# A change to a kernel

A Trainium2 kernel in raw Bass. Each change is traced through the code before it is run; then its result is given, and at the end why.

## The inputs

From the reference program:

~~~python
kernel_name = 'mk_gps_d2_gnn_r8_7fe35a'
~~~

The reference program's inputs, by name, type and shape:

~~~text
x: float32 [6250, 256]
src: int32 [100000]
dst: int32 [100000]
L0_gnn_w11: float32 [256, 256]
L0_gnn_b11: float32 [256]
L0_gnn_w12: float32 [256, 256]
L0_gnn_b12: float32 [256]
L0_gnn_w21: float32 [256, 256]
L0_gnn_b21: float32 [256]
L0_gnn_w22: float32 [256, 256]
L0_gnn_b22: float32 [256]
L0_mix_wq: float32 [256, 256]
L0_mix_wk: float32 [256, 256]
L0_mix_wv: float32 [256, 256]
L0_mix_wo: float32 [256, 256]
L0_mix_bo: float32 [256]
L0_mix_ln_k_g: float32 [64]
L0_mix_ln_k_b: float32 [64]
L0_mix_ln_v_g: float32 [64]
L0_mix_ln_v_b: float32 [64]
L0_ffn_weight: float32 [256, 256]
L0_ffn_bias: float32 [256]
L1_gnn_W: float32 [256, 64]
L1_gnn_Wl: float32 [4, 64]
L1_gnn_Wr: float32 [4, 64]
L1_gnn_b: float32 [64]
L1_mix_w_norm1: float32 [256]
L1_mix_w_qkv: float32 [256, 768]
L1_mix_w_out: float32 [256, 256]
L1_mix_b_out: float32 [256]
L1_mix_w_norm2: float32 [256]
L1_ffn_gamma: float32 [256]
L1_ffn_beta: float32 [256]
L1_ffn_Wr: float32 [256, 8]
L1_ffn_br: float32 [8]
L1_ffn_W1: float32 [8, 256, 512]
L1_ffn_b1: float32 [8, 512]
L1_ffn_W2: float32 [8, 512, 256]
L1_ffn_b2: float32 [8, 256]
~~~

## The kernel

This version passes the check below. Parts that the changes do not touch are left out, as marked.

~~~python
from contextlib import ExitStack
import concourse.bass as bass
from concourse import mybir
P = 128
N, D = 6250, 256
E = 100000
EDGE_ROOM = (E + 2 * P - 1) // P * P
TILES = (N + P - 1) // P
TAIL = N - (TILES - 1) * P
NPAD = TILES * P
LANES = 125
COLS = E // LANES
# ... lines 13 to 22 left out
RING = 8
# ... lines 24 to 30 left out
class Stage:
# ... lines 32 to 46 left out
    def sems(self, name, n=2):
        return [self.sem(f"{name}{k}") for k in range(n)]
# ... lines 49 to 89 left out
def cols(t, start, width):
    return t[:, bass.ds(start, width)]
def bins_of_round(nc, m, engine, r):
    return nc.values_load_multi_w_load_instructions(m.bin_row[0:1, bass.ds(r * RING, RING)], engines=(engine,),
# ... lines 94 to 97 left out
def stage_load(nc, m):
    with Stage(nc, "load") as st:
# ... lines 100 to 114 left out
        def _(sp):
# ... lines 116 to 134 left out
            for half in range(2):
                lo = 64 * half
# ... lines 137 to 219 left out
def stage_stats(nc, m, name, eps, with_rms=False):
    with Stage(nc, name) as st:
# ... lines 222 to 226 left out
        def _(v):
            flat = parts[:, :, :].rearrange("p i s -> p (i s)")
            with v.Fori(0, TILES // 7) as q:
                for k in range(7):
                    nc.vector.bn_stats(flat[:, bass.ds(q * 42 + k * 6, 6)], cols(m.X, q * (7 * D) + k * D, D))
# ... lines 232 to 266 left out
def stage_norm(nc, m):
    with Stage(nc, "norm") as st:
# ... lines 269 to 273 left out
        out_rx, out_xt = st.sems("out_rx"), st.sems("out_xt")
# ... lines 275 to 314 left out
        def _(sp):
            def tile(i, s, rows):
                sp.wait_ge(rx_made, i + 1)
                held(sp, ts)
                sp.dma_start(m.relu_xn_table[bass.ds(i * P, P), :], rx[s][:, :]).then_inc(out_rx[s], 16)
                sp.wait_ge(xt_made, i + 1)
                held(sp, ts)
                sp.dma_start(m.xnT[bass.ds(i * P, P), :], xt[s][:, :]).then_inc(out_xt[s], 16)
# ... lines 323 to 326 left out
class KeyValueSums:
# ... lines 328 to 338 left out
    def sp_load(self, sp, turns, i):
# ... lines 340 to 342 left out
        sp.dma_start(self.xt[:, :], self.m.xnT[bass.ds(i * P, P), :]).then_inc(self.xt_in, 16)
# ... lines 344 to 613 left out
        self.oh_made, self.before, self.counted, self.after = (
            st.sem(s) for s in ("oh_made", "before", "counted", "after"))
# ... lines 616 to 648 left out
class Scatter:
    def __init__(self, nc, m, st, which):
        self.nc, self.m, self.which = nc, m, which
        self.idx, self.pay = st.sb("lanes_idx", [LANES, 2, 8], I32), st.sb("lanes_pay", [LANES, 2, 8], I32)
        self.copied, self.sent, self.turns = st.sem("copied"), st.sems("sent"), st.sem("turns_sc")
    def columns(self, pool, first, count):
        def batch(c, s):
# ... lines 656 to 662 left out
            for k in range(8):
                pool.indirect_dma_start(self.m.edges[self.which].rearrange("(e a) -> e a", a=1),
                                        bass.IndirectOffsetOnAxis(ap=self.idx[:, s, k:k + 1], axis=0),
# ... lines 666 to 677 left out
                ranking.dve_one_hot(v, t_v, 0, 0)
                def chunk(c, s):
                    ranking.dve_read(v, t_v, c)
                    ranking.dve_rank(v, c, s)
                    if not (isinstance(c, int) and c == COLS // CH - 1):
                        ranking.dve_one_hot(v, t_v, c + 1, 1 - s)
                chunk(0, 0)
                chunk(1, 1)
                with v.Fori(1, COLS // CH // 2 - 1) as q:
                    chunk(q * 2, 0)
                    chunk(q * 2 + 1, 1)
                chunk(COLS // CH - 2, 0)
                chunk(COLS // CH - 1, 1)
                nc.vector.tensor_copy(m.rank_i[:, :], m.key[:, :]).then_inc(ranked, 1)
        @block.tensor
        def _(pe):
            with pe.If(pe.value_load(m.unsorted[0:1, 0:1], min_val=0, max_val=1) != 0):
                ranking.pe_begin(pe, t_t)
                def chunk(c, s):
                    ranking.pe_rest(pe, t_t, c, s)
                    if not (isinstance(c, int) and c == COLS // CH - 1):
                        ranking.pe_lanes_above(pe, t_t, c + 1, 1 - s)
                chunk(0, 0)
                chunk(1, 1)
                with pe.Fori(1, COLS // CH // 2 - 1) as q:
                    chunk(q * 2, 0)
                    chunk(q * 2 + 1, 1)
                chunk(COLS // CH - 2, 0)
                chunk(COLS // CH - 1, 1)
                ranking.pe_end()
        @block.gpsimd
        def _(pool):
            with pool.If(pool.value_load(m.unsorted[0:1, 0:1], min_val=0, max_val=1) != 0):
                pool.wait_ge(ranked, 1)
                scatter.columns(pool, 0, COLS)
def stage_slots(nc, m, which):
    with Stage(nc, f"slots{which}") as st:
        raw = st.sb("raw", [P, SC, P], I32)
        part = st.sb("part", [P, SC, P], I32)
        loc, nbr = st.sb("loc", [P, SC, P]), st.sb("nbr", [P, SC, P])
        bin_f2 = st.sb("bin_f2", [P, SC])
        pt = [st.ps(f"pt{k}") for k in range(4)]
        sorted_in, slots_ready, turned, bin_in = (st.sem(s) for s in ("sorted_in", "slots_ready", "turned", "bin_in"))
        block = st.block()
        @block.gpsimd
        def _(pool):
            for c in range(SC):
                pool.indirect_dma_start(raw[:, c, :], None, m.edges[which].rearrange("(r c) -> r c", c=P),
                                        bass.IndirectOffsetOnAxis(ap=m.off_i[:, c:c + 1], axis=1)).then_inc(sorted_in, 16)
            pool.wait_ge(sorted_in, 16 * SC)
        @block.sync
        def _(sp):
            sp.dma_start(m.bin_row[:, :], m.bin_dram[which].rearrange("(a c) -> a c", a=1)).then_inc(bin_in, 16)
            sp.wait_ge(bin_in, 16)
        @block.vector
        def _(v):
            nc.vector.tensor_scalar(bin_f2[:, :], m.bin_f[:, :], -float(P), None, ALU.mult)
            v.wait_ge(sorted_in, 16 * SC)
            shift, keep = (ALU.logical_shift_right, BITS), (ALU.bitwise_and, NOWHERE)
            own, other = (keep, shift) if which == 0 else (shift, keep)
            nc.vector.tensor_scalar(part[:, :, :], raw[:, :, :], own[1], None, own[0])
            v.drain()
            nc.vector.tensor_copy(loc[:, :, :], part[:, :, :])
            v.drain()
            nc.vector.tensor_scalar(part[:, :, :], raw[:, :, :], other[1], None, other[0])
            for c in range(SC):
                nc.vector.tensor_scalar(loc[:, c, :], loc[:, c, :], bin_f2[:, c:c + 1], None, ALU.add)
            v.drain()
            nc.vector.tensor_copy(nbr[:, :, :], part[:, :, :])
            v.drain().then_inc(slots_ready, 1)
            v.wait_ge(turned, 1)
            for k, t in enumerate((m.LOC, m.GI)):
                nc.vector.tensor_copy(t[:, 0:512], pt[2 * k][:, :])
                nc.vector.tensor_copy(t[:, 512:SC * P], pt[2 * k + 1][:, 0:SC * P - 512])
        @block.tensor
        def _(pe):
            pe.wait_ge(slots_ready, 1)
            for k, t in enumerate((loc, nbr)):
                for c in range(SC):
                    nc.tensor.transpose(pt[2 * k + c // 4][:, (c % 4) * P:(c % 4 + 1) * P], t[:, c, :], m.ident[:, :])
# ... lines 758 to 770 stand in the diff
        block = st.block()
        ROUNDS, CHUNKS = SLOT_TILES // RING, COLS // CH
        def in_rounds(eng, body):
            def four(q, ranked=True, keyed=4):
                for h in range(DEEP):
                    r = q * DEEP + h
                    body(r, h, r if rank_sources and ranked else None,
                         q * 2 + h // 2 if sum_keys and h < keyed else None)
            beside = CHUNKS // DEEP if rank_sources else TILES // 2
            four(0)
            with eng.Fori(1, beside - 1 if rank_sources else beside) as q:
                four(q)
            if rank_sources:
                four(beside - 1)
            else:
                four(beside, keyed=2)
                beside += 1
            if beside < ROUNDS // DEEP - 1:
                with eng.Fori(beside, ROUNDS // DEEP - 1) as q:
                    four(q, False, 0)
# ... lines 791 to 797 stand in the diff
                h = r % DEEP
                if r >= DEEP:
# ... lines 800 to 807 stand in the diff
                if not (isinstance(r, int) and r == ROUNDS - 1):
                    one_hots(r + 1, 1 - h % 2)
                if tile is not None and h % 2 == 0:
                    kv.act_square(act, ta, tile)
                if tile is not None and h % 2 == 1:
                    kv.act_root(act, ta, tile)
            def one_hots(r, h):
                if reused(r):
                    act.wait_ge(summed, (r - 1) * RING)
                    held(act, ta)
                for k in range(RING):
                    nc.scalar.activation(S[:, h, k, :], m.iota_row[:, :], ACT.Square, bias=cols(m.LOC, r * RING + k, 1), scale=-1.0)
                act.drain()
                half = S[:, h, :, :].rearrange("p k n -> p (k n)")
                nc.scalar.activation(half, half, ACT.Relu, bias=m.ones[:, 0:1], scale=-1.0).then_inc(s_made, 1)
            one_hots(0, 0)
            in_rounds(act, ahead)
        if sum_keys:
            @block.sync
            def _(sp):
                in_twos(sp, TILES - 1, lambda i, s: kv.sp_load(sp, ts, i))
                kv.sp_load(sp, ts, TILES - 1)
                sp.wait_ge(kv.xt_in, TILES * 16)
        @block.vector
        def _(v):
            def tile(r, h, chunk, keys):
                if chunk is not None:
                    ranking.dve_read(v, tv, r)
                    if not last_chunk(r):
                        ranking.dve_one_hot(v, tv, r + 1, 1 - h % 2)
                if keys is not None and h % 2 == 0 and not (isinstance(keys, int) and keys == 0):
                    kv.dve_norm(v, tv, keys - 1)
                starts = [v.snap(b * AW) for b in bins_of_round(nc, m, DVE, r)]
                for k in range(RING):
                    v.drain()
                    v.wait_ge(summed, r * RING + k + 1)
                    acc = cols(m.ACC, starts[k], D)
                    nc.vector.tensor_tensor(acc, acc, ps[k % NB][:, 0:D], ALU.add).then_inc(added, 1)
                if keys is not None and h % 2 == 1:
                    kv.dve_center(v, tv, keys)
                if chunk is not None:
                    ranking.dve_rank(v, r, h % 2)
            if sum_keys:
                nc.vector.memset(kv.vn[:, :, :], 1.0)
            if rank_sources:
                ranking.dve_one_hot(v, tv, 0, 0)
            in_rounds(v, tile)
            if sum_keys:
                kv.dve_norm(v, tv, TILES - 1)
                kv.dve_end(v)
            if rank_sources:
                nc.vector.tensor_copy(m.rank_i[:, :], m.key[:, :])
# ... lines 860 to 866 stand in the diff
                    if k % 2 == 0 and (k >= NB or not (isinstance(r, int) and r == 0)):
                        pe.wait_ge(added, r * RING + k - 2)
                        held(pe, tt)
                    nc.tensor.matmul(ps[k % NB][:, 0:D], S[:, h % 2, k, :], msg[:, h * RING + k, :], start=True,
                                     stop=True).then_inc(summed, 1)
                if keys is not None and h % 2 == 0:
                    if not (isinstance(keys, int) and keys == 0):
                        kv.pe_sums(pe, tt, keys - 1)
                    kv.pe_project(pe, tt, keys)
                if chunk is not None:
                    ranking.pe_rest(pe, tt, r, h % 2)
                if chunk is not None and not last_chunk(r):
                    ranking.pe_lanes_above(pe, tt, r + 1, 1 - h % 2)
            if rank_sources:
                ranking.pe_begin(pe, tt)
            if sum_keys:
                kv.pe_begin()
            in_rounds(pe, sums)
            if rank_sources:
                ranking.pe_end()
            if sum_keys:
                kv.pe_sums(pe, tt, TILES - 1)
                kv.pe_end()
def stage_mlp(nc, m, name, w1, b1, w2, b2, last, columns):
    with Stage(nc, name) as st:
        two = lambda n, w: [st.sb(f"{n}{s}", [P, w]) for s in range(2)]
        mw1p = st.sb("mw1p", [P, 2])
        late = st.sem("late")
        hs, ht, h1, a, b, xt = two("hs", D), two("ht", D), two("h1", D), two("a", D), two("b", D), two("xt", D)
        pt, ph, po = ([st.ps(f"{n}{s}") for s in range(2)] for n in ("pt", "ph", "po"))
        scatter = Scatter(nc, m, st, 1)
        taken, turned, ht_made, h1_ps, h1_made, out_ps, out_made = (
            st.sem(n) for n in ("taken", "turned", "ht_made", "h1_ps", "h1_made", "out_ps", "out_made"))
        stored, xt_in = st.sems("stored"), st.sems("xt_in")
        tv, ta, tt, tp, ts = (st.sem(n) for n in ("turns_v", "turns_a", "turns_t", "turns_p", "turns_s"))
        block = st.block()
        @block.scalar
        def _(act):
            def first(i, s):
                if reused(i):
                    act.wait_ge(turned, i - 1)
                    held(act, ta)
                nc.scalar.copy(hs[s][:, :], cols(m.ACC, i * AW, D)).then_inc(taken, 1)
            def tile(i, s, rows):
                if isinstance(i, int) and i == 0:
                    first(0, 0)
                if not (isinstance(i, int) and i == TILES - 1):
                    first(i + 1, 1 - s)
                act.wait_ge(turned, i + 1)
                if reused(i):
                    act.wait_ge(h1_ps, i - 1)
                held(act, ta)
                nc.scalar.copy(ht[s][:, :], pt[s][:, 0:D]).then_inc(ht_made, 1)
                act.wait_ge(h1_ps, i + 1)
                if reused(i):
                    act.wait_ge(out_ps, i - 1)
                held(act, ta)
                for c in range(2):
                    nc.scalar.activation(h1[s][:, c * P:c * P + P], ph[s][:, c * P:c * P + P], ACT.Relu, bias=b1[:, c:c + 1])
                act.drain().then_inc(h1_made, 1)
            over_tiles(act, tile)
        @block.tensor
        def _(pe):
            def turn(i, s):
                pe.wait_ge(taken, i + 1)
                if reused(i):
                    pe.wait_ge(ht_made, i - 1)
                held(pe, tt)
                for c in range(2):
                    tr = nc.tensor.transpose(pt[s][:, c * P:c * P + P], hs[s][:, c * P:c * P + P], m.ident[:, :])
                tr.then_inc(turned, 1)
            def second(i, s):
                pe.wait_ge(h1_made, i + 1)
                if reused(i):
                    pe.wait_ge(out_made, i - 1)
                if last:
                    pe.wait_ge(xt_in[s], dma_count(i, s))
                held(pe, tt)
                if last:
                    for c in range(2):
# ... lines 947 to 998 left out
        def _(sp):
# ... lines 1000 to 1006 left out
            def store(i, s, rows):
                sp.wait_ge(out_made, i + 1)
                held(sp, ts)
                sp.dma_start(m.conv1_table[bass.ds(i * P, P), :], a[s][:, :]).then_inc(stored[s], 16)
            def load(i, s, rows):
# ... lines 1012 to 1014 left out
                sp.dma_start(xt[s][:, :], m.xnT[bass.ds(i * P, P), :]).then_inc(xt_in[s], 16)
# ... lines 1016 to 1086 left out
def stage_attn_kv(nc, m, columns):
    W2 = P + 1
    with Stage(nc, "akv") as st:
# ... lines 1090 to 1099 left out
        out_xt, out_g = st.sems("out_xt"), st.sems("out_g")
# ... lines 1101 to 1214 left out
        def _(sp):
            def tile(i, s, rows):
                sp.wait_ge(xt_made, i + 1)
                held(sp, ts)
                sp.dma_start(m.xrT[bass.ds(i * P, P), :], xt[s][:, :]).then_inc(out_xt[s], 16)
                sp.wait_ge(g_made, i + 1)
                held(sp, ts)
                sp.dma_start(m.attn_table[bass.ds(i * P, P), :], g[s][:, 0:GW]).then_inc(out_g[s], 16)
# ... lines 1223 to 1226 left out
def stage_attn_q(nc, m, columns):
    with Stage(nc, "aq") as st:
# ... lines 1229 to 1237 left out
        xt_in = st.sems("xt_in")
# ... lines 1239 to 1242 left out
        def _(sp):
            def load(i, s, rows):
# ... lines 1245 to 1247 left out
                sp.dma_start(xt[s][:, :], m.xrT[bass.ds(i * P, P), :]).then_inc(xt_in[s], 16)
# ... lines 1249 to 1367 left out
def stage_attn_add(nc, m):
    with Stage(nc, "aadd") as st:
# ... lines 1370 to 1375 left out
        def _(v):
            with v.Fori(0, TILES // 7) as q:
                for k in range(7):
                    nc.vector.bn_stats(parts[:, bass.ds(q * 42 + k * 6, 6)], cols(m.ACC, q * (7 * AW) + k * AW, D))
# ... lines 1380 to 1405 left out
def stage_gat(nc, m):
    with Stage(nc, "gat") as st:
        DEEP = 4
        msg = st.sb("msg", [P, DEEP * RING, GW])
        SB = st.sb("SB", [P, DEEP, RING, P], BF16)
        S = st.sb("S", [P, 2, RING, P])
        ST = st.sb("ST", [P, 2, RING, P], BF16)
        M = st.sb("M", [P, DEEP * RING, AW])
# ... lines 1414 to 1418 left out
        NB = 4
        ps = [st.ps(f"ps{k}") for k in range(NB)]
        got = st.sems("got", DEEP)
# ... lines 1422 to 1428 left out
        def staggered(eng, step):
            for r in range(-DEEP, DEEP):
                step(r, r % DEEP)
            with eng.Fori(1, ROUNDS // DEEP - 1) as q:
                for h in range(DEEP):
                    step(q * DEEP + h, h)
            for r in range(ROUNDS - DEEP, ROUNDS):
                step(r, r % DEEP)
        there = lambda r: not isinstance(r, int) or 0 <= r < ROUNDS
        later = lambda r, n: not isinstance(r, int) or r >= n
        ahead = lambda h, n: (h + n) % DEEP
        def landed(r, h):
            return (r - h) * (16 * RING // DEEP) + 16 * RING
        def bank_of(h, k):
            return ps[k % NB][:, 0:AW]
        @block.gpsimd
        def _(pool):
            for r in range(ROUNDS):
                h = r % DEEP
                if r >= DEEP:
                    pool.wait_ge(m_made, r - DEEP + 1)
                for k in range(RING):
                    t = r * RING + k
                    pool.indirect_dma_start(msg[:, h * RING + k, :], None, m.attn_table,
                                            bass.IndirectOffsetOnAxis(ap=m.GI[:, t:t + 1], axis=0)).then_inc(got[h], 16)
        @block.scalar
        def _(act):
            def one_hots(r, h):
                if later(r, DEEP):
                    act.wait_ge(turned, r - DEEP + 1)
# ... lines 1459 to 1463 left out
            def step(r, h):
# ... lines 1465 to 1479 left out
                if there(r + 2):
                    act.wait_ge(lk_made, r + 3)
                    if later(r + 2, DEEP):
# ... lines 1483 to 1488 left out
        def _(pe):
            pe.wait_ge(el_cut, 1)
            def sums(r, h, k, bank):
# ... lines 1492 to 1495 left out
                if later(r, 1) or k >= NB:
                    pe.wait_ge(added, t - NB + 1)
                held(pe, tt)
                nc.tensor.matmul(bank, S[:, h % 2, k, :], M[:, h * RING + k, :], start=True, stop=True).then_inc(summed, 1)
            def step(r, h):
                g, half = ahead(h, 3), (h + 3) % 2
# ... lines 1502 to 1513 left out
                if there(r + 3):
# ... lines 1515 to 1518 left out
                    for j in range(RING):
                        mm = nc.tensor.matmul(pel[half][:, j * 12:j * 12 + 12], ST[:, half, j, :],
# ... lines 1521 to 1528 left out
        def _(v):
# ... lines 1530 to 1547 left out
            def step(r, h):
                if there(r):
                    starts = [v.snap(b * AW) for b in bins_of_round(nc, m, DVE, r)]
                if there(r + 2):
                    g, half = ahead(h, 2), h % 2
                    z = zz[:, half, :, :]
                    v.wait_ge(el_made, r + 3)
                    v.wait_ge(got[g], landed(r + 2, g))
# ... lines 1556 to 1558 left out
                    nc.vector.tensor_reduce(z, pel[half][:, 0:12 * RING].rearrange("p (k c q) -> p k q c", c=3, q=4),
# ... lines 1560 to 1568 left out
                if there(r + 2):
                    v.wait_ge(z_made, r * 2 + 6)
                    held(v, tv)
                    nc.vector.scalar_tensor_tensor(out=lk[:, half, :, :], in0=z, scalar=0.2, in1=z,
# ... lines 1573 to 1631 left out
def stage_router(nc, m):
    with Stage(nc, "router") as st:
# ... lines 1634 to 1638 left out
        out_xm, zero_out = st.sems("out_xm"), st.sem("zero_out")
# ... lines 1640 to 1701 left out
        def _(sp):
# ... lines 1703 to 1706 left out
            def tile(i, s, n):
                sp.wait_ge(xm_made, i + 1)
                held(sp, ts)
                sp.dma_start(m.xm[bass.ds(i * P, P), :], xm[s][:, :]).then_inc(out_xm[s], 16)
# ... lines 1711 to 1819 left out
def stage_dispatch(nc, m):
    with Stage(nc, "dispatch") as st:
        xm = [st.sb(f"xm{s}", [P, D]) for s in range(4)]
        at = [st.sb(f"at{s}", [P, 2], I32) for s in range(4)]
        xm_in, at_made, sent, w_in = st.sems("xm_in", 4), st.sem("at_made"), st.sems("sent", 4), st.sem("w_in")
# ... lines 1825 to 1827 left out
        def _(sp):
            def load(i, s, rows):
# ... lines 1830 to 1832 left out
                sp.dma_start(xm[s][:, :], m.xm[bass.ds(i * P, P), :]).then_inc(xm_in[s], 16)
# ... lines 1834 to 1855 left out
        def _(pool):
            def tile(i, s, rows):
# ... lines 1858 to 1860 left out
                for k in range(2):
                    pool.indirect_dma_start(m.expert_in, bass.IndirectOffsetOnAxis(ap=at[s][0:rows, k:k + 1], axis=0),
# ... lines 1863 to 1866 left out
def stage_experts(nc, m):
    with Stage(nc, "experts") as st:
# ... lines 1869 to 1871 left out
        x_in, turned, xt_made, h_ps, hb_made, hg_made, h_turned, ht_made, y_ps, y_made, stored = (
            st.sems("x_in"), *(st.sem(n) for n in ("turned", "xt_made", "h_ps", "hb_made", "hg_made", "h_turned",
                                                   "ht_made", "y_ps", "y_made")), st.sems("stored"))
# ... lines 1875 to 1877 left out
        def experts_of(engine, t):
            lo, n = (t, 1) if first(t) else (t - 1, 2)
            e = nc.values_load_multi_w_load_instructions(m.exp_row[0:1, bass.ds(lo, n)], engines=(engine,), min_val=0,
# ... lines 1881 to 1884 left out
        def _(sp):
            def store(t, s):
                sp.wait_ge(y_made, t + 1)
                held(sp, ts)
                sp.dma_start(m.expert_out[bass.ds(t * P, P), :], y[s][:, :]).then_inc(stored[s], 16)
            def tile(t, s):
# ... lines 1891 to 1893 left out
                sp.dma_start(xe[s][:, :], m.expert_in[bass.ds(t * P, P), :]).then_inc(x_in[s], 16)
# ... lines 1895 to 1986 left out
def stage_combine(nc, m):
    with Stage(nc, "combine") as st:
        y1, y2, o = ([st.sb(f"{n}{s}", [P, D]) for s in range(4)] for n in ("y1", "y2", "o"))
        at = [st.sb(f"at{s}", [P, 2], I32) for s in range(4)]
        at_made, got, out_made, stored = st.sem("at_made"), st.sems("got", 4), st.sem("out_made"), st.sems("stored", 4)
# ... lines 1992 to 2004 left out
        def _(pool):
            def tile(i, s, rows):
# ... lines 2007 to 2010 left out
                for k, y in enumerate((y1, y2)):
                    pool.indirect_dma_start(y[s][0:rows, :], None, m.expert_out,
                                            bass.IndirectOffsetOnAxis(ap=at[s][0:rows, k:k + 1], axis=0)).then_inc(got[s], 16)
            over_tiles_by_four(pool, tile)
        @block.vector
        def _(v):
            def tile(i, s, rows):
                v.wait_ge(got[s], 2 * dma_count_of_four(i, s))
# ... lines 2019 to 2021 left out
                x = m.X[0:rows, bass.ds(i * D, D)]
                nc.vector.scalar_tensor_tensor(out=y1[s][0:rows, :], in0=y1[s][0:rows, :], scalar=m.gate[0:rows, 0, bass.ds(i, 1)],
                                               in1=x, op0=ALU.mult, op1=ALU.add)
                v.drain()
                nc.vector.scalar_tensor_tensor(out=o[s][0:rows, :], in0=y2[s][0:rows, :], scalar=m.gate[0:rows, 1, bass.ds(i, 1)],
# ... lines 2027 to 2029 left out
        def _(sp):
            def tile(i, s, rows):
                sp.wait_ge(out_made, i + 1)
                held(sp, ts)
                sp.dma_start(m.out[bass.ds(i * P, rows), :], o[s][0:rows, :]).then_inc(stored[s], 16)
# ... lines 2035 to 2080 left out
def stages(nc, m):
    with ExitStack() as graph:
# ... lines 2083 to 2085 left out
        m.GI = sb("GI", [P, SC * P], I32)
# ... lines 2087 to 2172 left out
~~~

## The check

Each version is built for the chip and then run in the instruction-level simulator with its race detector on. The run must end, and the outputs must be finite and agree with the reference within bounds. A version can fail by a data race, a semaphore race, a deadlock, NaN or inf, wrong values, a read of memory that it has not written, or a refusal by the build. The simulator fills memory that was never written with NaN and refuses most reads of bytes that still belong to an earlier tile.

## Change 1, to the kernel above

~~~diff
--- before.py
+++ after.py
@@ -758,13 +758,13 @@
             pe.drain().then_inc(turned, 1)
 def stage_conv(nc, m, name, table, rank_sources, sum_keys):
     with Stage(nc, name) as st:
-        NB, DEEP = 4, 4
+        NB, DEEP, HALF = 4, 4, RING // 2
         msg = st.sb("msg", [P, DEEP * RING, D])
         S = st.sb("S", [P, 2, RING, P])
         ps = [st.ps(f"ps{k}") for k in range(NB)]
         ranking = Ranking(nc, m, st) if rank_sources else None
         kv = KeyValueSums(nc, m, st) if sum_keys else None
-        got = st.sems("got", DEEP)
+        got = [st.sems(f"got{h}_", 2) for h in range(DEEP)]
         s_made, summed, added = st.sem("s_made"), st.sem("summed"), st.sem("added")
         tv, tt, ta = (st.sem(n) for n in ("turns_v", "turns_t", "turns_a"))
         ts = st.sem("turns_s")
@@ -791,7 +791,7 @@
             four(ROUNDS // DEEP - 1, False, 0)
         last_chunk = lambda r: isinstance(r, int) and r == CHUNKS - 1
         def landed(r, h):
-            return (r - h) * (16 * RING // DEEP) + 16 * RING
+            return (r - h) * (16 * HALF // DEEP) + 16 * HALF
         @block.gpsimd
         def _(pool):
             for r in range(ROUNDS):
@@ -800,8 +800,10 @@
                     pool.wait_ge(summed, (r - DEEP + 1) * RING)
                 for k in range(RING):
                     t = r * RING + k
+                    if k % HALF == 0 and r >= 1:
+                        pool.wait_ge(got[(r - 1) % DEEP][k // HALF], ((r - 1) // DEEP + 1) * 16 * HALF)
                     pool.indirect_dma_start(msg[:, h * RING + k, :], None, table,
-                                            bass.IndirectOffsetOnAxis(ap=m.GI[:, t:t + 1], axis=0)).then_inc(got[h], 16)
+                                            bass.IndirectOffsetOnAxis(ap=m.GI[:, t:t + 1], axis=0)).then_inc(got[h][k // HALF], 16)
         @block.scalar
         def _(act):
             def ahead(r, h, chunk, tile):
@@ -860,7 +862,8 @@
         @block.tensor
         def _(pe):
             def sums(r, h, chunk, keys):
-                pe.wait_ge(got[h], landed(r, h))
+                for half in range(2):
+                    pe.wait_ge(got[h][half], landed(r, h))
                 pe.wait_ge(s_made, r + 1)
                 held(pe, tt)
                 for k in range(RING):
~~~

### Trace

1. Hunks in order.
 - Hunk 1: adds `HALF = RING // 2` = 4. The flat list `got = st.sems("got", DEEP)` (4 semaphores) becomes four lists of two, named `got0_0` to `got3_1`.
 - Hunk 2: `landed` uses HALF in place of RING.
 - Hunk 3: the gpsimd queue gains a wait at k = 0 and k = 4 of each round from round 1, on the previous round's matching half. The gather's increment moves to `got[h][k // HALF]`.
 - Hunk 4: the PE waits on both halves of slot h instead of one semaphore.
 - `msg`, `S`, `ps`, `m.GI`, `summed` and `added` keep their shapes and indices.

2. Is every use of `got` converted? In stage_conv the semaphore appears at its creation, in the gather's `.then_inc`, in the new pool wait and in `sums`. The scalar body waits on `summed` through `held(act, ta)`. The vector body waits on `summed`. The sync body deals with `kv.xt_in`. `Ranking(nc, m, st)` and `KeyValueSums(nc, m, st)` are built before `got` exists and do not receive it. stage_gat and stage_combine have their own local `got`. `st.sems(name, n=2)` returns `self.sem(f"{name}{k}")`, so the eight names are distinct and `got[h][half]` is a semaphore. No stale use of a list as a semaphore remains.

3. Does the semaphore count matter? Four more are taken in this stage. The core has 256, of which some are reserved. The visible ones here number about a dozen plus those of the two helpers, whose full lists are partly left out. Growth of four is small.

4. Is the PE target right? The new `landed(r, h)` is `(r - h) * (16 * 4 // 4) + 64` = (r - h)·16 + 64.
 - r = 0, h = 0: 64. Round 0's first half issues k = 0..3 on `got[0][0]`, 4·16 = 64; the second half issues k = 4..7 on `got[0][1]`, also 64.
 - r = 3, h = 3: 64, equal to the first use of slot 3.
 - r = 4, h = 0: 128, the total after two uses.
 - r = 21, h = 1: 20·16 + 64 = 384; slot 1's uses are rounds 1, 5, 9, 13, 17, 21, six of them, 6·64 = 384.
 - Last round R - 1, h = 3: (R - 4)·16 + 64 = 16R, and R/4 uses of 64 give 16R.
 Each target equals everything issued on that semaphore up to and including round r, so all eight messages are present before the matmuls. Inside the Fori, `r - h` is q·4 for the register form, a plain multiple like before.

5. Is the pool target right? `((r - 1) // DEEP + 1) * 16 * HALF`, with a Python integer r.
 - r = 1: `got[0]`, (0 + 1)·64 = 64; round 0 has been issued in full.
 - r = 4: `got[3]`, (3 // 4 + 1)·64 = 64; slot 3 used once.
 - r = 5: `got[0]`, (4 // 4 + 1)·64 = 128; slot 0 used in rounds 0 and 4.
 - r = 22: `got[1]`, (21 // 4 + 1)·64 = 384, as in step 4.
 At k = 4 the index is `k // HALF` = 1, whose four gathers of round r - 1 all precede on the same queue. At r = 0 the test `r >= 1` skips the wait, so `(r - 1) % DEEP` never picks an unused slot.

6. Can the new waits close a cycle? Each waits only on gathers already issued by the same queue. Those transfers complete without any later Pool instruction; the Trainium skill states that DMA engines do not wait on semaphores, any wait happening on the issuing sequencer. The older wait, `summed >= (r - DEEP + 1) * RING`, at r = 4 needs 8. The PE reaches 8 from round 0's gathers (issued), `s_made >= 1`, and `added`, which the vector engine gives from round 0 sums. At r = 5 it needs 16, met from round 1, issued long before. None of those depends on round r. The queue is slowed to about one round in flight, but no one waits for a gather that is held behind its own consumer.

7. Can different increments meet a wait? The skill warns that DMAs in flight sharing one semaphore can fill an intermediate count early. Here four share one, so the count must be the total issued. For slot h's next use, round r + 4, to post, the pool must first pass `summed >= (r + 1) * RING`. The PE counts to that only after both `got[h][half]` waits of round r have passed. So while the PE waits for round r, only round r's four gathers can be raising that semaphore, from 64·(uses - 1) to 64·uses, and only full completion of all four reaches it. The pool's wait for round r - 1 sits before round r + 3 is issued on the same queue, so nothing of r + 3 can contribute. Both waiters see a monotonic count; no clear is added.

8. Is the message slot protected? Writing `msg[:, h * RING + k, :]` of round r follows the retained `summed` wait for round r - 4, whose increments ride on the matmuls that read it. Round 7 writes slots 24..31 after `summed` reaches 32, i.e. round 3 fully multiplied. Reads at the PE follow both halves: matmul k = 0..3 are covered by half 0, k = 4..7 by half 1, and both waits stand before `held(pe, tt)` and the first matmul. The body of `held` is left out, but its place after the last wait is kept.

9. Neighbours on Pool: a wait now stands between gathers k = 3 and k = 4. The gather reads `m.GI[:, t:t+1]`, made in an earlier stage, and the wait alters no operand. The indexing is still `t = r * RING + k`. At the end, the last round's halves are both awaited by the PE, so no transfer is open when the block ends.

10. Largest count: `m.LOC` holds at most SC·P columns, below or at 1024 as the two PSUM pieces of 512 allow, so at most 128 rounds and 32·64 = 2048 on a semaphore, half of what one `got[h]` held before.

11. Weighing: no wrong count, cycle or uncovered access was found. The riskiest new access is the matmul reading the second half of `msg`; `pe.wait_ge(got[h][half], landed(r, h))` for half = 1, with the exact total, closes it. The forecast is that the version runs to its end with unchanged values.

Verdict before the run: it passes the check (chance of passing: 95 in 100).

### Result

The version passed the check. It also gave the right result on a Trainium2 chip.

## Why change 1 passed

A near version failed with a semaphore race:

~~~text
SemaphoreRace: Pool (I-1598) waits for semaphore $104 conv1_got0 >= 16, which can be met by Pool (I-1586) (incremented it to 16) and also by Pool (I-1595) (incremented it to 64): on hardware the wait may pass after either.
~~~

From that version to this one:

~~~diff
--- before.py
+++ after.py
@@ -759,5 +759,5 @@
 def stage_conv(nc, m, name, table, rank_sources, sum_keys):
     with Stage(nc, name) as st:
-        NB, DEEP, BEHIND = 4, 4, 4
+        NB, DEEP, HALF = 4, 4, RING // 2
         msg = st.sb("msg", [P, DEEP * RING, D])
         S = st.sb("S", [P, 2, RING, P])
@@ -765,5 +765,5 @@
         ranking = Ranking(nc, m, st) if rank_sources else None
         kv = KeyValueSums(nc, m, st) if sum_keys else None
-        got = st.sems("got", DEEP)
+        got = [st.sems(f"got{h}_", 2) for h in range(DEEP)]
         s_made, summed, added = st.sem("s_made"), st.sem("summed"), st.sem("added")
         tv, tt, ta = (st.sem(n) for n in ("turns_v", "turns_t", "turns_a"))
@@ -792,5 +792,5 @@
         last_chunk = lambda r: isinstance(r, int) and r == CHUNKS - 1
         def landed(r, h):
-            return (r - h) * (16 * RING // DEEP) + 16 * RING
+            return (r - h) * (16 * HALF // DEEP) + 16 * HALF
         @block.gpsimd
         def _(pool):
@@ -801,9 +801,8 @@
                 for k in range(RING):
                     t = r * RING + k
-                    if t >= BEHIND:
-                        o, j = divmod(t - BEHIND, RING)
-                        pool.wait_ge(got[o % DEEP], (o // DEEP * RING + j + 1) * 16)
+                    if k % HALF == 0 and r >= 1:
+                        pool.wait_ge(got[(r - 1) % DEEP][k // HALF], ((r - 1) // DEEP + 1) * 16 * HALF)
                     pool.indirect_dma_start(msg[:, h * RING + k, :], None, table,
-                                            bass.IndirectOffsetOnAxis(ap=m.GI[:, t:t + 1], axis=0)).then_inc(got[h], 16)
+                                            bass.IndirectOffsetOnAxis(ap=m.GI[:, t:t + 1], axis=0)).then_inc(got[h][k // HALF], 16)
         @block.scalar
         def _(act):
@@ -864,5 +863,6 @@
         def _(pe):
             def sums(r, h, chunk, keys):
-                pe.wait_ge(got[h], landed(r, h))
+                for half in range(2):
+                    pe.wait_ge(got[h][half], landed(r, h))
                 pe.wait_ge(s_made, r + 1)
                 held(pe, tt)
~~~

The easiest break is the added throttle, a wait on a semaphore that four gathers share. It holds because its target, `((r - 1) // DEEP + 1) * 16 * HALF`, equals everything issued on `got[(r - 1) % DEEP][k // HALF]` by then: 64 at r = 1, 128 at r = 5. The next use of that semaphore is in round r + 3, later on the same queue, so no later gather can fill the count. The PE's wait on both halves is exact too, since round r + 4 must first pass `pool.wait_ge(summed, (r - DEEP + 1) * RING)`.

The near version had `BEHIND` = 4 and one semaphore per slot. At t = 4 it waited for `got[0]` at `(o // DEEP * RING + j + 1) * 16` = 16, with four gathers already issued on it. The message names `conv1_got0 >= 16`, met by I-1586 (to 16) or I-1595 (to 64), likely the first and fourth gathers of round 0. Sixteen counts did not identify the first one.

The rule comes from the message. The DMA page of the Trainium skill agrees: engines finish independently, and DMAs in flight that share a semaphore can fill an intermediate count. The near version on a chip: not run.

The trace in hindsight. The forecast was right. Step 7 decided it: with four gathers per semaphore and nothing that orders their completions, the target must be the total issued, and the next use of the slot is held back behind the waiter. Steps 4 and 5 supply the numbers, and they recount: 384 for round 21, 16R at the end, 64 and 128 for the throttle. Step 2 has one false phrase, that the scalar body "waits on `summed` through `held(act, ta)`"; the code has its own line, `act.wait_ge(summed, (r - 1) * RING)`, with `held` after it. Steps 3 and 8 touch left-out lines, the helpers' semaphores and the body of `held`; the build and run settle that neither fails here.

To carry over. When a DMA queue is throttled by waiting on its own completion semaphore, check that each increment of that semaphore which the target does not count is ordered after the wait or after the increments that it counts.
